# A change to a kernel

A Trainium2 kernel in Tile. Each change is traced through the code before it is run; then its result is given, and at the end why.

## The inputs

The reference program's inputs, by name, type and shape:

~~~text
x: float32 [2, 128, 64, 64]
L0_conv_ln1_w: float32 [128]
L0_conv_w_qkv: float32 [640, 128]
L0_conv_w_dw: float32 [640, 1, 3, 3]
L0_conv_temperature: float32 [4, 1, 1]
L0_conv_w_po: float32 [128, 128]
L0_conv_ln2_w: float32 [128]
L0_conv_w_proj: float32 [128, 128]
L0_conv_b_proj: float32 [128]
L1_conv_w2: float32 [128, 128, 1, 3]
L1_conv_p6w: float32 [1, 128, 7, 1]
L1_conv_w7: float32 [128, 1, 1, 5]
L1_conv_w8: float32 [128, 1, 5, 5]
L1_conv_p9w: float32 [1, 1, 7, 128]
L2_conv_kr_w: float32 [32, 32, 64, 33]
L2_conv_kr_x: float32 [32, 32, 64, 33]
L2_conv_kr_y: float32 [32, 32, 64, 33]
L2_conv_kr_z: float32 [32, 32, 64, 33]
L2_conv_ki_w: float32 [32, 32, 64, 33]
L2_conv_ki_x: float32 [32, 32, 64, 33]
L2_conv_ki_y: float32 [32, 32, 64, 33]
L2_conv_ki_z: float32 [32, 32, 64, 33]
L3_conv_wq: float32 [128, 128]
L3_conv_bq: float32 [128]
L3_conv_wk: float32 [128, 128]
L3_conv_bk: float32 [128]
L3_conv_wv: float32 [128, 128]
L3_conv_bv: float32 [128]
~~~

## The kernel

This version passes the check below. Parts that the changes do not touch are left out, as marked.

~~~python
import math
from contextlib import ExitStack
import numpy as np
import concourse.bass as bass
import concourse.tile as tile
from concourse import mybir
from concourse._compat import with_exitstack
F32 = mybir.dt.float32
AF = mybir.ActivationFunctionType
ALU = mybir.AluOpType
AX = mybir.AxisListType
PSUM = bass.MemoryType.PSUM
B, C, H, W = 2, 128, 64, 64
S = H * W
CH = 512
NCH = S // CH
ROWS = CH // W
NQT = S // 128
# ... lines 19 to 29 left out
    first = dict(k)
# ... lines 31 to 67 left out
    where, at, parts = {}, 0, []
    for name, a in blocks.items():
        full = np.zeros((128, a.shape[1]), np.float32)
# ... lines 71 to 86 left out
    for n, _ in enumerate(main):
        if n % every == every - 1:
            next(side, None)
    for _ in side:
        pass
def _group_stats(nc, pool, psum_tile, x, cst, eps_t):
    st = pool.tile([128, NCH, 6], F32, tag="gn_st", name="gn_st")
    for c in range(NCH):
        nc.vector.bn_stats(st[:, c, :], x[:, c * CH : (c + 1) * CH])
    mv = pool.tile([128, 2], F32, tag="gn_mv", name="gn_mv")
    nc.vector.bn_aggr(mv, st)
    pm = psum_tile()
    nc.tensor.matmul(pm[:, 0:1], cst["group"], mv[:, 0:1], start=True, stop=True)
    mean = pool.tile([128, 1], F32, tag="gn_mean", name="gn_mean")
    nc.vector.tensor_copy(mean, pm[:, 0:1])
    d = pool.tile([128, 1], F32, tag="gn_d", name="gn_d")
    nc.vector.tensor_sub(d, mv[:, 0:1], mean)
    e = pool.tile([128, 1], F32, tag="gn_e", name="gn_e")
    nc.vector.scalar_tensor_tensor(e, d, d, mv[:, 1:2], ALU.mult, ALU.add)
    pv = psum_tile()
    nc.tensor.matmul(pv[:, 0:1], cst["group"], e, start=True, stop=True)
    sd = pool.tile([128, 1], F32, tag="gn_sd", name="gn_sd")
    nc.scalar.activation(sd, pv[:, 0:1], AF.Sqrt, bias=eps_t)
    rstd = pool.tile([128, 1], F32, tag="gn_rstd", name="gn_rstd")
    nc.vector.reciprocal(rstd, sd)
    return mean, rstd
def _normalized(nc, out, x, mean, rstd):
    nc.vector.tensor_scalar(out, x, mean, rstd, ALU.subtract, ALU.mult)
# ... lines 115 to 123 left out
    pm = pool.tile([128, nh, NQT, NCH], F32, tag="max_part", name="max_part")
# ... lines 125 to 129 left out
                ps = ps_pool.tile([128, 2, CH], F32, tag="sp", name="ps_max")
# ... lines 131 to 143 left out
        pt = ps_pool.tile([128, 2, CH], F32, tag="sp", name="ps_maxt")
# ... lines 145 to 150 left out
def _attn_pass(nc, p_pool, ps_pool, acc_pool, blocks, q, k, values, hs, d, nh, done):
    waiting = []
    acc = [None]
    def multiply(qb, kt, p, w):
        if kt == 0 and p == 0:
            acc[0] = acc_pool.tile([128, CH], F32, tag="acc", name="ps_acc")
        for jj in range(2):
            r = hs * (p + jj)
            nc.tensor.matmul(
                acc[0][r : r + hs, :],
                values(kt, p + jj),
                w[:, jj, :],
                start=(kt == 0),
                stop=(kt == NQT - 1),
            )
        if kt == NQT - 1 and p + 2 == nh:
            done(qb, acc[0])
    for qb in range(NCH):
        qm = blocks[qb % len(blocks)]
        _own_rows(nc, qm, q, slice(qb * CH, (qb + 1) * CH), hs, d + 1, nh)
        for kt in range(NQT):
            for p in range(0, nh, 2):
                ps = ps_pool.tile([128, 2, CH], F32, tag="sp", name="ps_s")
# ... lines 174 to 183 left out
                waiting.append((qb, kt, p, w))
                if len(waiting) > 1:
                    multiply(*waiting.pop(0))
# ... lines 187 to 191 left out
def _layer0_general(ctx, tc, X, a, cst, eps5):
    nc = tc.nc
    HS, D, NH = 64, 32, 2
    one = ctx.enter_context(tc.tile_pool(name="l0_one", bufs=1))
    small = ctx.enter_context(tc.tile_pool(name="l0_small", bufs=2))
    spp = ctx.enter_context(tc.tile_pool(name="l0_sp", bufs=3, space=PSUM))
    accp = ctx.enter_context(tc.tile_pool(name="l0_acc", bufs=2, space=PSUM))
    def sp():
        return spp.tile([128, 2, CH], F32, tag="sp", name="ps_sp")
    def acc():
        return accp.tile([128, CH], F32, tag="acc", name="ps_acc")
    ident = cst["ident"]
    w_po = one.tile([128, 128], F32, name="w_po")
# ... lines 205 to 207 left out
    ln1 = _col(nc, one, a["L0_conv_ln1_w"], "ln1")
    ln2 = _col(nc, one, a["L0_conv_ln2_w"], "ln2")
    b_pr = _col(nc, one, a["L0_conv_b_proj"], "b_pr")
    temp = one.tile([128, 1], F32, name="temp")
# ... lines 212 to 215 left out
    wc = one.tile([128, 9, 5 * C], F32, name="wc")
    with tc.tile_pool(name="l0_w", bufs=2) as wp:
        w_qkv = wp.tile([128, 5 * C], F32, name="w_qkv", bufs=1)
        nc.sync.dma_start(w_qkv, a["L0_conv_w_qkv"])
        for t in range(9):
            w_dw = wp.tile([128, 5 * C], F32, name="w_dw")
# ... lines 222 to 225 left out
    vt = one.tile([128, NQT, 2, 3, 32], F32, name="vt")
# ... lines 227 to 233 left out
    def inverse_std(pool, y):
        pc = acc()
        nc.tensor.matmul(pc, cst["center"], y, start=True, stop=True)
        sq = pool.tile([128, CH], F32, tag="ch", name="sq")
        nc.scalar.activation(sq, pc, AF.Square)
        pv = acc()
        nc.tensor.matmul(pv, cst["mean"], sq, start=True, stop=True)
        sd = pool.tile([128, CH], F32, tag="ch", name="sd")
        nc.scalar.activation(sd, pv, AF.Sqrt, bias=eps5)
        r = pool.tile([128, CH], F32, tag="ch", name="r")
        nc.vector.reciprocal(r, sd)
        return r
    def convolved(xn, grp, c):
        ps = acc()
        out = ps.rearrange("p (h w) -> p h w", w=W)
        for t in range(9):
            nc.tensor.matmul(
                out,
                wc[:, t, grp * C : (grp + 1) * C],
                xn[:, c * ROWS + t // 3 : (c + 1) * ROWS + t // 3, t % 3 : t % 3 + W],
                start=(t == 0),
                stop=(t == 8),
            )
        return ps
    def top(t):
        return _max_pass(nc, small, spp, ident, max_blocks, qs[t], ks[t], HS, D, NH)
    def inverse_norm(pool, ss, name):
        n = pool.tile([128, 1], F32, tag=name, name=name)
        nc.vector.tensor_reduce(n, ss, AX.X, ALU.add)
        nc.scalar.activation(n, n, AF.Sqrt)
        nc.vector.tensor_scalar_max(n, n, 1e-12)
        nc.vector.reciprocal(n, n)
        return n
    for b in range(B):
        x = X[:, b, :]
        with tc.tile_pool(name="l0_xn", bufs=1) as xp, tc.tile_pool(name="l0_ch", bufs=5) as cp:
            mean, rstd = _group_stats(nc, small, acc, x, cst, eps5)
            xn = xp.tile([128, H + 2, W + 2], F32, name="xn")
# ... lines 272 to 276 left out
                g = cp.tile([128, CH], F32, tag="ch", name="g")
# ... lines 278 to 287 left out
            ss = small.tile([128, 4, NCH], F32, tag="ss", name="ss")
# ... lines 289 to 291 left out
                    junk = cp.tile([128, CH], F32, tag="ch", name="junk")
# ... lines 293 to 302 left out
            sc = small.tile([128, 1], F32, tag="sc", name="sc")
# ... lines 304 to 311 left out
            def channels_and_values():
                gram = sp()
                for c in range(NCH):
                    raw = cp.tile([128, 2, CH], F32, tag="ch2", name="raw", bufs=2)
                    for n, grp in ((0, 3), (1, 4)):
                        ps = convolved(xn, grp, c)
                        junk = cp.tile([128, CH], F32, tag="ch", name="junk")
# ... lines 319 to 321 left out
                    tok = cp.tile([128, 2, CH], F32, tag="ch2", name="tok", bufs=2)
# ... lines 323 to 343 left out
                g2 = small.tile([128, 128], F32, tag="g2", name="g2", bufs=1)
                nc.vector.tensor_scalar_mul(g2, gram[:, 0, :128], nk2)
                pt = sp()
# ... lines 347 to 358 left out
                a2 = small.tile([128, 128], F32, tag="a2", name="a2", bufs=1)
# ... lines 360 to 364 left out
                for c in range(NCH):
                    ps = convolved(xn, 2, c)
                    v = cp.tile([128, CH], F32, tag="ch", name="v")
                    nc.scalar.copy(v, ps)
                    yield
                    po = acc()
                    nc.tensor.matmul(po, a2, v, start=True, stop=True)
                    nc.scalar.copy(o[:, c * CH : (c + 1) * CH], po)
                    pt = sp()
# ... lines 374 to 384 left out
        with tc.tile_pool(name="l0_p", bufs=3) as pp, tc.tile_pool(name="l0_fin", bufs=5) as cp:
            q_blocks = _zero_blocks(nc, cp, 2, NH, CH, "q_block")
            def attend(t):
                def values(kt, j):
                    return vt[:, kt, t, j : j + 2, :].rearrange("p a d -> p (a d)")
                def done(qb, ac):
                    cols = slice(qb * CH, (qb + 1) * CH)
                    rec = cp.tile([128, CH], F32, tag="ch", name="rec")
# ... lines 393 to 396 left out
                    o1 = cp.tile([128, CH], F32, tag="ch", name="o1")
                    rows = slice(64 * t, 64 * t + 64)
# ... lines 399 to 411 left out
            for c in range(NCH):
                cols = slice(c * CH, (c + 1) * CH)
                ps = acc()
                nc.tensor.matmul(ps, w_po, o[:, cols], start=True, stop=True)
                y = cp.tile([128, CH], F32, tag="ch", name="y")
                nc.scalar.copy(y, ps)
                r = inverse_std(cp, y)
                yn = cp.tile([128, CH], F32, tag="ch", name="yn")
# ... lines 420 to 424 left out
def _layer1(ctx, tc, X, a, cst, eps5):
    nc = tc.nc
    one = ctx.enter_context(tc.tile_pool(name="l1_one", bufs=1))
    two = ctx.enter_context(tc.tile_pool(name="l1_two", bufs=2))
    psp = ctx.enter_context(tc.tile_pool(name="l1_ps", bufs=4, space=PSUM))
    pcp = ctx.enter_context(tc.tile_pool(name="l1_pc", bufs=1, space=PSUM))
    ident = cst["ident"]
    def bank():
        return psp.tile([128, CH], F32, tag="bank", name="ps_bank")
    w2 = one.tile([128, 3, C], F32, name="w2")
# ... lines 435 to 448 left out
    for b in range(B):
        x = X[:, b, :]
        xi = x.rearrange("p (h w) -> p h w", w=W)
        mean, rstd = _group_stats(nc, two, bank, x, cst, eps5)
# ... lines 453 to 463 left out
        for u in range(0, 32, 4):
# ... lines 465 to 467 left out
            pt = bank()
# ... lines 469 to 480 left out
        for c in range(NCH):
            ps = bank()
            pv = ps.rearrange("p (h w) -> p h w", w=W)
# ... lines 484 to 518 left out
        for c in range(NCH):
            ps = bank()
            pv = ps.rearrange("p (h w) -> p h w", w=W)
# ... lines 522 to 537 left out
            cols = slice(c * CH, (c + 1) * CH)
            nc.vector.tensor_add(x[:, cols], ps, x[:, cols])
@with_exitstack
def _layer2(ctx, tc, X, a, cst, src, eps5):
    nc = tc.nc
    one = ctx.enter_context(tc.tile_pool(name="l2_one", bufs=1))
    wpool = ctx.enter_context(tc.tile_pool(name="l2_w", bufs=3))
    two = ctx.enter_context(tc.tile_pool(name="l2_two", bufs=2))
    psp = ctx.enter_context(tc.tile_pool(name="l2_ps", bufs=2, space=PSUM))
    ident = cst["ident"]
# ... lines 548 to 551 left out
    for b in range(B):
        x = X[:, b, :]
        mean, rstd = _group_stats(nc, two, bank, x, cst, eps5)
        for w0 in range(0, W, 4):
# ... lines 556 to 559 left out
            pt = bank()
# ... lines 561 to 566 left out
            gt = two.tile([128, 256], F32, name="gt")
# ... lines 568 to 583 left out
    for f0 in range(0, H, FROWS):
# ... lines 585 to 599 left out
        for pair in range(0, FROWS, 2):
            e = two.tile([128, 2, FW, 4, B, 3], F32, name="e")
            for fl in range(2):
                fh = f0 + pair + fl
                m = min(fh, H - fh)
                for b in range(B):
                    pt = bank()
# ... lines 607 to 613 left out
                    yt = two.tile([128, CH], F32, name="yt")
# ... lines 615 to 647 left out
        for b in range(B):
            pt = bank()
# ... lines 650 to 660 left out
            pq = bank()
            for gq in range(FROWS):
                nc.tensor.matmul(
                    pq[:, gq * 128 : (gq + 1) * 128],
# ... lines 665 to 669 left out
            for gq in range(FROWS):
                fh = f0 + gq
                dst = z[:, b, :, :, min(fh, H - fh)].rearrange("p w c -> p c w")
                got = pq[:, gq * 128 : (gq + 1) * 128].rearrange("p (c w) -> p c w", c=2)
# ... lines 674 to 677 left out
    for b in range(B):
        xi = X[:, b, :].rearrange("p (h w) -> p h w", w=W)
        for w0 in range(0, W, 4):
            pt = bank()
            for i in range(4):
                nc.tensor.transpose(
                    pt[: 2 * FH, i * 128 : (i + 1) * 128],
                    z[:, b, w0 + i, :, :].rearrange("p c f -> p (c f)"),
                    ident,
                )
            zt = two.tile([2 * FH, 4, 128], F32, name="zt")
            nc.scalar.copy(zt.rearrange("p i c -> p (i c)"), pt[: 2 * FH, :])
            po = bank()
            for i in range(4):
                nc.tensor.matmul(
                    po[:, i * H : (i + 1) * H], zt[:, i, :], k["inv_h"], start=True, stop=True
                )
            dst = xi[:, :, w0 : w0 + 4].rearrange("p h w -> p w h")
            nc.vector.tensor_add(dst, po[:, : 4 * H].rearrange("p (w h) -> p w h", w=4), dst)
@with_exitstack
def _layer3_general(ctx, tc, X, a, cst, src, out, eps5):
    nc = tc.nc
    HS, D, NH = 32, 16, 4
    SCALE = 1.0 / math.sqrt(C)
    one = ctx.enter_context(tc.tile_pool(name="l3_one", bufs=1))
    qkp = ctx.enter_context(tc.tile_pool(name="l3_qk", bufs=2))
    two = ctx.enter_context(tc.tile_pool(name="l3_two", bufs=2))
    pp = ctx.enter_context(tc.tile_pool(name="l3_p", bufs=3))
    spp = ctx.enter_context(tc.tile_pool(name="l3_sp", bufs=3, space=PSUM))
    accp = ctx.enter_context(tc.tile_pool(name="l3_acc", bufs=2, space=PSUM))
    ident = cst["ident"]
    k3 = _load_consts(nc, one, src, 2)
    def sp():
        return spp.tile([128, 2, CH], F32, tag="sp", name="ps_sp")
# ... lines 712 to 722 left out
    nc.sync.dma_start(bv, a["L3_conv_bv"].to_broadcast([128, 192]))
    max_blocks = _zero_blocks(nc, one, 3, NH, 128, "max_block")
    q_blocks = _zero_blocks(nc, one, 2, NH, CH, "q_block")
    def normalized(b):
        x = X[:, b, :]
        mean, rstd = _group_stats(nc, two, lambda: sp()[:, 0, :], x, cst, eps5)
        g = one.tile([128, S], F32, tag="g", name="g")
        for c in range(NCH):
            cols = slice(c * CH, (c + 1) * CH)
            _normalized(nc, g[:, cols], x[:, cols], mean, rstd)
        return g
    def queries_keys(g, t):
        q = qkp.tile([128, S], F32, tag="q", name="q")
        k = qkp.tile([128, S], F32, tag="k", name="k")
        for c in range(NCH):
            cols = slice(c * CH, (c + 1) * CH)
            ps = sp()
            nc.tensor.matmul(ps[:, 0, :], wq[:, t, :], g[:, cols], start=True, stop=True)
            nc.tensor.matmul(ps[:, 1, :], wk[:, t, :], g[:, cols], start=True, stop=True)
            nc.vector.tensor_scalar(
                q[:, cols], ps[:, 0, :], bq[:, t : t + 1], SCALE, ALU.add, ALU.mult
            )
            nc.vector.tensor_scalar_add(k[:, cols], ps[:, 1, :], bk[:, t : t + 1])
        return q, k
    def all_values(g):
        vt = one.tile([128, NQT, 4, 3, 16], F32, tag="vt", name="vt")
        for kt in range(0, NQT, 4):
            ps = sp()
            for i in range(4):
                got = ps[:, i // 2, (i % 2) * 192 : (i % 2 + 1) * 192]
                nc.tensor.matmul(
                    got, g[:, (kt + i) * 128 : (kt + i + 1) * 128], wv, start=True, stop=True
                )
            for i in range(4):
                got = ps[:, i // 2, (i % 2) * 192 : (i % 2 + 1) * 192]
                to = vt[:, kt + i].rearrange("p g a d -> p (g a d)")
                nc.vector.tensor_add(to, got, bv)
        return vt
    def attend(b, t, q, k, vt):
        rows = slice(64 * t, 64 * t + 64)
        def values(kt, j):
            i = j % 2
            return vt[:, kt, 2 * t + j // 2, i : i + 2, :].rearrange("p a d -> p (a d)")
        def done(qb, ac):
            cols = slice(qb * CH, (qb + 1) * CH)
            u = two.tile([128, CH], F32, tag="ch", name="u", bufs=4)
            nc.vector.tensor_copy(u, ac)
            ps = sp()
            nc.tensor.matmul(ps[rows, 0, :], k3["sel_out"], u, start=True, stop=True)
            nc.tensor.matmul(ps[rows, 1, :], k3["sel_sum"], u, start=True, stop=True)
            rec = two.tile([128, CH], F32, tag="ch", name="rec", bufs=4)
            nc.vector.reciprocal(rec[rows, :], ps[rows, 1, :])
            o = two.tile([128, CH], F32, tag="ch", name="o", bufs=4)
            nc.vector.tensor_mul(o[rows, :], ps[rows, 0, :], rec[rows, :])
            nc.vector.tensor_add(o[rows, :], o[rows, :], X[rows, b, cols])
            nc.sync.dma_start(out[b, rows, cols], o[rows, :])
        return _attn_pass(
            nc, pp, spp, accp, q_blocks, q, k, values, HS, D, NH, done
        )
    def top(q, k):
        return _max_pass(nc, two, spp, ident, max_blocks, q, k, HS, D, NH)
    g = normalized(0)
    qk = [queries_keys(g, 0)]
    for _ in top(*qk[0]):
        pass
    for b in range(B):
        vt = all_values(g)
        qk.append(queries_keys(g, 1))
        _weave(attend(b, 0, *qk[-2], vt), top(*qk[-1]), 1)
        if b + 1 < B:
            g = normalized(b + 1)
            qk.append(queries_keys(g, 0))
            _weave(attend(b, 1, *qk[-2], vt), top(*qk[-1]), 1)
        else:
            for _ in attend(b, 1, *qk[-1], vt):
                pass
LIMIT = 60.0
def _attn_four(nc, p_pool, ps_pool, q, k, multiply):
    waiting = []
    for qb in range(NCH):
        for kt in range(NQT):
            ps = [ps_pool.tile([128, 2, CH], F32, tag="sp", name="ps_s") for _ in range(2)]
            for j in range(4):
                rows = slice(32 * j, 32 * j + 32)
                nc.tensor.matmul(
                    ps[j // 2][:, j % 2, :],
                    k[rows, kt * 128 : (kt + 1) * 128],
                    q[rows, qb * CH : (qb + 1) * CH],
                    start=True,
                    stop=True,
                )
            w = []
            for p in range(2):
                w.append(p_pool.tile([128, 2, CH], F32, tag="weights", name="weights"))
                nc.scalar.activation(w[p], ps[p], AF.Exp)
            waiting.append((qb, kt, w))
            if len(waiting) > 1:
                multiply(*waiting.pop(0))
            yield
    for x in waiting:
        multiply(*x)
    yield
def _all_ones_blocks(nc, pool):
    t = pool.tile([128, 128], F32, name="head_sum")
    nc.gpsimd.memset(t, 0.0)
# ... lines 828 to 839 stand in the diff
    def sp():
        return spp.tile([128, 2, CH], F32, tag="sp", name="ps_sp")
# ... lines 842 to 847 stand in the diff
    nc.sync.dma_start(w_pr, a["L0_conv_w_proj"])
    ln1 = _col(nc, one, a["L0_conv_ln1_w"], "ln1")
    ln2 = _col(nc, one, a["L0_conv_ln2_w"], "ln2")
    b_pr = _col(nc, one, a["L0_conv_b_proj"], "b_pr")
    temp = one.tile([128, 1], F32, name="temp")
    for h in range(4):
        nc.sync.dma_start(
# ... lines 855 to 970 stand in the diff
            nc.vector.tensor_scalar(
                lg[hh, :], pt[hh, 0, hh], nq2[hh, :], temp[hh, :], ALU.mult, ALU.mult
            )
        nm = small.tile([128, 1], F32, tag="nm2", name="nm2")
        nc.vector.tensor_reduce(nm, lg, AX.X, ALU.max, negate=True)
        sm = small.tile([128, 1], F32, tag="sm2", name="sm2")
        nc.scalar.activation(lg, lg, AF.Exp, bias=nm, accum_out=sm)
        nc.vector.reciprocal(sm, sm)
        a2 = small.tile([128, 128], F32, tag="a2", name="a2", bufs=1)
        nc.gpsimd.memset(a2, 0.0)
# ... lines 981 to 1038 stand in the diff
    SCALE = 1.0 / math.sqrt(C)
    one = ctx.enter_context(tc.tile_pool(name="f3_one", bufs=1))
    qkp = ctx.enter_context(tc.tile_pool(name="f3_qk", bufs=2))
    two = ctx.enter_context(tc.tile_pool(name="f3_two", bufs=2))
    pp = ctx.enter_context(tc.tile_pool(name="f3_p", bufs=6))
    spp = ctx.enter_context(tc.tile_pool(name="f3_sp", bufs=3, space=PSUM))
    accp = ctx.enter_context(tc.tile_pool(name="f3_acc", bufs=2, space=PSUM))
    k3 = _load_consts(nc, one, src, 2)
    def sp():
        return spp.tile([128, 2, CH], F32, tag="sp", name="ps_sp")
    wq = one.tile([128, 2, 128], F32, name="wq")
    nc.sync.dma_start(wq, a["L3_conv_wq"])
    wk = one.tile([128, 2, 128], F32, name="wk")
    nc.sync.dma_start(wk, a["L3_conv_wk"])
    wv = one.tile([128, 192], F32, name="wv")
    nc.sync.dma_start(wv, a["L3_conv_wv"])
    bq = one.tile([128, 2], F32, name="bq")
    nc.sync.dma_start(bq, a["L3_conv_bq"])
    bk = one.tile([128, 2], F32, name="bk")
    nc.sync.dma_start(bk, a["L3_conv_bk"])
    bv = one.tile([128, 192], F32, name="bv")
    nc.sync.dma_start(bv, a["L3_conv_bv"].to_broadcast([128, 192]))
    head_sum = _all_ones_blocks(nc, one)
    def normalized(b):
        x = X[:, b, :]
        mean, rstd = _group_stats(nc, two, lambda: sp()[:, 0, :], x, cst, eps5)
        g = one.tile([128, S], F32, tag="g", name="g")
        for c in range(NCH):
            cols = slice(c * CH, (c + 1) * CH)
            _normalized(nc, g[:, cols], x[:, cols], mean, rstd)
        return g
    def queries_keys(g, b, t):
        q = qkp.tile([128, S], F32, tag="q", name="q")
        k = qkp.tile([128, S], F32, tag="k", name="k")
        for c in range(NCH):
            cols = slice(c * CH, (c + 1) * CH)
            ps = sp()
            nc.tensor.matmul(ps[:, 0, :], wq[:, t, :], g[:, cols], start=True, stop=True)
            nc.tensor.matmul(ps[:, 1, :], wk[:, t, :], g[:, cols], start=True, stop=True)
            nc.vector.tensor_scalar(
                q[:, cols], ps[:, 0, :], bq[:, t : t + 1], SCALE, ALU.add, ALU.mult
            )
            nc.vector.tensor_scalar_add(k[:, cols], ps[:, 1, :], bk[:, t : t + 1])
        mq = two.tile([128, 1], F32, tag="mq", name="mq")
        nc.vector.tensor_reduce(mq, q, AX.X, ALU.max, apply_absolute_value=True)
        mk = two.tile([128, 1], F32, tag="mk", name="mk")
        nc.vector.tensor_reduce(mk, k, AX.X, ALU.max, apply_absolute_value=True)
        nc.vector.tensor_mul(mq, mq, mk)
        ps = sp()
        nc.tensor.matmul(ps[:, 0, 0:1], head_sum, mq, start=True, stop=True)
        n = 1 + 2 * b + t
        nc.vector.tensor_copy(worst[:, n : n + 1], ps[:, 0, 0:1])
        return q, k
    def all_values(g):
        vt = one.tile([128, NQT, 4, 3, 16], F32, tag="vt", name="vt")
        for kt in range(0, NQT, 4):
            ps = sp()
            for i in range(4):
                got = ps[:, i // 2, (i % 2) * 192 : (i % 2 + 1) * 192]
                nc.tensor.matmul(
                    got, g[:, (kt + i) * 128 : (kt + i + 1) * 128], wv, start=True, stop=True
                )
            for i in range(4):
                got = ps[:, i // 2, (i % 2) * 192 : (i % 2 + 1) * 192]
                to = vt[:, kt + i].rearrange("p g a d -> p (g a d)")
                nc.vector.tensor_add(to, got, bv)
        return vt
    def attend(b, t, q, k, vt):
        rows = slice(64 * t, 64 * t + 64)
        acc = [None]
        def multiply(qb, kt, w):
            if kt == 0:
                acc[0] = accp.tile([128, CH], F32, tag="acc", name="ps_acc")
            for j in range(4):
                i = j % 2
                nc.tensor.matmul(
                    acc[0][32 * j : 32 * j + 32, :],
                    vt[:, kt, 2 * t + j // 2, i : i + 2, :].rearrange("p a d -> p (a d)"),
                    w[j // 2][:, i, :],
                    start=(kt == 0),
                    stop=(kt == NQT - 1),
                )
            if kt == NQT - 1:
                done(qb, acc[0])
        def done(qb, ac):
            cols = slice(qb * CH, (qb + 1) * CH)
            u = two.tile([128, CH], F32, tag="ch", name="u", bufs=4)
            nc.vector.tensor_copy(u, ac)
            ps = sp()
            nc.tensor.matmul(ps[rows, 0, :], k3["sel_out"], u, start=True, stop=True)
            nc.tensor.matmul(ps[rows, 1, :], k3["sel_sum"], u, start=True, stop=True)
            rec = two.tile([128, CH], F32, tag="ch", name="rec", bufs=4)
            nc.vector.reciprocal(rec[rows, :], ps[rows, 1, :])
            o = two.tile([128, CH], F32, tag="ch", name="o", bufs=4)
            nc.vector.tensor_mul(o[rows, :], ps[rows, 0, :], rec[rows, :])
            nc.vector.tensor_add(o[rows, :], o[rows, :], X[rows, b, cols])
            nc.sync.dma_start(out[b, rows, cols], o[rows, :])
        return _attn_four(nc, pp, spp, q, k, multiply)
    for b in range(B):
        g = normalized(b)
        vt = all_values(g)
        for t in range(2):
            q, k = queries_keys(g, b, t)
            for _ in attend(b, t, q, k, vt):
                pass
def _inputs(tc, keep, a):
    nc = tc.nc
    X = keep.tile([128, B, S], F32, name="X")
    for b in range(B):
        for i in range(4):
            cols = slice(i * (S // 4), (i + 1) * (S // 4))
            nc.sync.dma_start(X[:, b, cols], a["x"][b, :, cols])
    cst = _load_consts(nc, keep, a["consts0"], 0)
    eps5 = keep.tile([128, 1], F32, name="eps5")
    nc.vector.memset(eps5, 1e-5)
    return X, cst, eps5
@with_exitstack
def _general(ctx, tc, a, out):
    keep = ctx.enter_context(tc.tile_pool(name="g_keep", bufs=1))
    X, cst, eps5 = _inputs(tc, keep, a)
    _layer0_general(tc, X, a, cst, eps5)
    _layer1(tc, X, a, cst, eps5)
    _layer2(tc, X, a, cst, a["consts1"], eps5)
    _layer3_general(tc, X, a, cst, a["consts2"], out, eps5)
@with_exitstack
def kernel_body(ctx, tc, a, out):
    nc = tc.nc
    flagp = ctx.enter_context(tc.tile_pool(name="flag", bufs=1))
    within = flagp.tile([1, 1], mybir.dt.int32, name="within")
    with tc.tile_pool(name="keep", bufs=1) as keep:
        X, cst, eps5 = _inputs(tc, keep, a)
        worst = keep.tile([128, 1 + 2 * B], F32, name="worst")
        _layer0(tc, X, a, cst, eps5, worst)
        _layer1(tc, X, a, cst, eps5)
        _layer2(tc, X, a, cst, a["consts1"], eps5)
        _layer3(tc, X, a, cst, a["consts2"], out, eps5, worst)
        with tc.tile_pool(name="flag_ps", bufs=1, space=PSUM) as fp:
            most = keep.tile([128, 1], F32, name="most")
            nc.vector.tensor_reduce(most, worst, AX.X, ALU.max)
            pt = fp.tile([1, 128], F32, name="ps_most")
            nc.tensor.transpose(pt, most, cst["ident"])
            top = keep.tile([1, 1], F32, name="top")
            nc.vector.tensor_reduce(top, pt, AX.X, ALU.max)
# ... lines 1182 to 1185 left out
def _laid_out(inputs):
    get = {k: np.asarray(v) for k, v in inputs.items()}
    a = {"x": get["x"].reshape(B, C, S)}
# ... lines 1189 to 1191 left out
    for k in ("w_qkv", "w_po", "w_proj"):
        a[f"L0_conv_{k}"] = get[f"L0_conv_{k}"].T
    a["L0_conv_w_dw"] = get["L0_conv_w_dw"].reshape(5 * C, 9).T
    a["L1_conv_w2"] = get["L1_conv_w2"].reshape(C, C, 3).transpose(1, 2, 0)
    a["L1_conv_p6w"] = get["L1_conv_p6w"].reshape(C, 7)
    a["L1_conv_w7"] = get["L1_conv_w7"].reshape(C, 5)
    a["L1_conv_w8"] = get["L1_conv_w8"].reshape(C, 25)
    a["L1_conv_p9w"] = get["L1_conv_p9w"].reshape(1, 7 * C)
    for part in "ri":
        for n in "wxyz":
            a[f"L2_conv_k{part}_{n}"] = get[f"L2_conv_k{part}_{n}"]
    for n in "qk":
        w = np.zeros((C, 8, 32), np.float32)
        w[:, :, :16] = get[f"L3_conv_w{n}"].T.reshape(C, 8, 16)
        bias = np.zeros((8, 32), np.float32)
# ... lines 1207 to 1212 left out
    bias = np.ones((4, 3, 16), np.float32)
    bias[:, ::2] = get["L3_conv_bv"].reshape(4, 2, 16)
    a["L3_conv_wv"], a["L3_conv_bv"] = w.reshape(C, 192), bias.reshape(1, 192)
    for i, (array, _) in enumerate(_CONSTS):
# ... lines 1217 to 1233 left out
~~~

## The check

Each version is built for the chip and then run in the instruction-level simulator with its race detector on. The run must end, and the outputs must be finite and agree with the reference within bounds. A version can fail by a data race, a semaphore race, a deadlock, NaN or inf, wrong values, a read of memory that it has not written, or a refusal by the build. The simulator fills memory that was never written with NaN and refuses most reads of bytes that still belong to an earlier tile. Tile gives a tile its slot at its first write; tiles of one tag take their slots in the order in which the code first writes them, while other ready work may be reordered; a deadlock over slots is found when the kernel is built.

## Change 1, to the kernel above

~~~diff
--- before.py
+++ after.py
@@ -828,12 +828,35 @@
     for j in range(4):
         nc.gpsimd.memset(t[32 * j : 32 * j + 32, 32 * j : 32 * j + 32], 1.0)
     return t
+BLOCKS = [(0, 16, 0, 15), (14, 16, 15, 14), (28, 16, 29, 14), (42, 16, 43, 14), (56, 8, 57, 7)]
+def _power(nc, pool, out, x, least, add, exponent):
+    nc.vector.tensor_scalar(out, x, least, add, ALU.max, ALU.add)
+    nc.gpsimd.tensor_tensor(out, out, exponent.to_broadcast(list(out.shape)), ALU.pow)
+def _group_stats_pow(nc, pool, psum_tile, x, cst, mhalf):
+    st = pool.tile([128, NCH, 6], F32, tag="gn_st", name="gn_st")
+    for c in range(NCH):
+        nc.vector.bn_stats(st[:, c, :], x[:, c * CH : (c + 1) * CH])
+    mv = pool.tile([128, 2], F32, tag="gn_mv", name="gn_mv")
+    nc.vector.bn_aggr(mv, st)
+    pm = psum_tile()
+    nc.tensor.matmul(pm[:, 0:1], cst["group"], mv[:, 0:1], start=True, stop=True)
+    mean = pool.tile([128, 1], F32, tag="gn_mean", name="gn_mean")
+    nc.vector.tensor_copy(mean, pm[:, 0:1])
+    d = pool.tile([128, 1], F32, tag="gn_d", name="gn_d")
+    nc.vector.tensor_sub(d, mv[:, 0:1], mean)
+    e = pool.tile([128, 1], F32, tag="gn_e", name="gn_e")
+    nc.vector.scalar_tensor_tensor(e, d, d, mv[:, 1:2], ALU.mult, ALU.add)
+    pv = psum_tile()
+    nc.tensor.matmul(pv[:, 0:1], cst["group"], e, start=True, stop=True)
+    rstd = pool.tile([128, 1], F32, tag="gn_rstd", name="gn_rstd")
+    _power(nc, pool, rstd, pv[:, 0:1], 0.0, 1e-5, mhalf)
+    return mean, rstd
 @with_exitstack
 def _layer0(ctx, tc, X, a, cst, eps5, worst):
     nc = tc.nc
     one = ctx.enter_context(tc.tile_pool(name="f0_one", bufs=1))
     small = ctx.enter_context(tc.tile_pool(name="f0_small", bufs=2))
-    cp = ctx.enter_context(tc.tile_pool(name="f0_ch", bufs=5))
+    cp = ctx.enter_context(tc.tile_pool(name="f0_ch", bufs=4))
     pp = ctx.enter_context(tc.tile_pool(name="f0_p", bufs=6))
     spp = ctx.enter_context(tc.tile_pool(name="f0_sp", bufs=3, space=PSUM))
     accp = ctx.enter_context(tc.tile_pool(name="f0_acc", bufs=2, space=PSUM))
@@ -842,6 +865,12 @@
     def acc():
         return accp.tile([128, CH], F32, tag="acc", name="ps_acc")
     ident = cst["ident"]
+    mhalf = one.tile([128, 1], F32, name="mhalf")
+    nc.vector.memset(mhalf, -0.5)
+    w_qkv = one.tile([128, 5 * C], F32, name="w_qkv")
+    nc.sync.dma_start(w_qkv, a["L0_conv_w_qkv"])
+    w_dw = one.tile([9, 5 * C], F32, name="w_dw")
+    nc.sync.dma_start(w_dw, a["L0_conv_w_dw"])
     w_po = one.tile([128, 128], F32, name="w_po")
     nc.sync.dma_start(w_po, a["L0_conv_w_po"])
     w_pr = one.tile([128, 128], F32, name="w_pr")
@@ -855,116 +884,199 @@
             temp[32 * h : 32 * h + 32, :], a["L0_conv_temperature"][h].to_broadcast([32, 1])
         )
     nc.vector.tensor_scalar_mul(worst[:, 0:1], temp, -32.0)
-    nc.vector.scalar_tensor_tensor(
-        worst[:, 0:1], temp, 32.0, worst[:, 0:1], ALU.mult, ALU.max
-    )
+    nc.vector.scalar_tensor_tensor(worst[:, 0:1], temp, 32.0, worst[:, 0:1], ALU.mult, ALU.max)
     ones = one.tile([128, 32], F32, name="ones")
     nc.gpsimd.memset(ones, 1.0)
-    wc = one.tile([128, 9, 5 * C], F32, name="wc")
-    with tc.tile_pool(name="f0_w", bufs=2) as wp:
-        w_qkv = wp.tile([128, 5 * C], F32, name="w_qkv", bufs=1)
-        nc.sync.dma_start(w_qkv, a["L0_conv_w_qkv"])
+    wd = one.tile([128, 5, 9], F32, name="wd")
+    pw = acc()
+    for g in range(5):
+        nc.tensor.transpose(pw[:, g * 9 : g * 9 + 9], w_dw[:, g * C : (g + 1) * C], ident[:9, :9])
+    nc.vector.tensor_copy(wd.rearrange("p g t -> p (g t)"), pw[:, :45])
+    dq = one.tile([128, 9, C], F32, name="dq")
+    for t in range(9):
+        nc.vector.tensor_scalar_mul(dq[:, t, :], ident, wd[:, 0, t : t + 1])
+    pads = [one.tile([128, 17, W + 2], F32, name=f"pad{i}") for i in range(4)]
+    for p in pads:
+        nc.gpsimd.memset(p, 0.0)
+    turn = [0]
+    q1 = one.tile([128, S], F32, name="q1")
+    k1 = one.tile([128, S], F32, name="k1")
+    v = one.tile([128, S], F32, name="v")
+    vt = one.tile([128, NQT, C], F32, name="vt")
+    xn = one.tile([128, S], F32, name="xn")
+    def pointwise(grp, blk):
+        a0, n, o0, _ = BLOCKS[blk]
+        pad = pads[turn[0] % len(pads)]
+        turn[0] += 1
+        ps = sp()
+        for i in range(0, n, ROWS):
+            nc.tensor.matmul(
+                ps[:, i // ROWS, :],
+                w_qkv[:, grp * C : (grp + 1) * C],
+                xn[:, (a0 + i) * W : (a0 + i + ROWS) * W],
+                start=True,
+                stop=True,
+            )
+        r0 = a0 - (o0 - 1)
+        if blk == 0:
+            nc.gpsimd.memset(pad[:, 0, :], 0.0)
+        if blk == len(BLOCKS) - 1:
+            nc.gpsimd.memset(pad[:, n, :], 0.0)
+        nc.scalar.copy(
+            pad[:, r0 : r0 + n, 1 : W + 1],
+            ps.rearrange("p k (h w) -> p (k h) w", w=W)[:, :n, :],
+        )
+        return pad
+    def depthwise(grp, blk, pad, out):
+        on = BLOCKS[blk][3]
         for t in range(9):
-            w_dw = wp.tile([128, 5 * C], F32, name="w_dw")
-            nc.scalar.dma_start(w_dw, a["L0_conv_w_dw"][t : t + 1, :].to_broadcast([128, 5 * C]))
-            nc.vector.tensor_mul(wc[:, t, :], w_qkv, w_dw)
-    def inverse_std(pool, y):
-        pc = acc()
-        nc.tensor.matmul(pc, cst["center"], y, start=True, stop=True)
-        sq = pool.tile([128, CH], F32, tag="ch", name="sq")
-        nc.scalar.activation(sq, pc, AF.Square)
-        pv = acc()
-        nc.tensor.matmul(pv, cst["mean"], sq, start=True, stop=True)
-        sd = pool.tile([128, CH], F32, tag="ch", name="sd")
-        nc.scalar.activation(sd, pv, AF.Sqrt, bias=eps5)
-        r = pool.tile([128, CH], F32, tag="ch", name="r")
-        nc.vector.reciprocal(r, sd)
-        return r
-    def convolved(xn, grp, c):
-        ps = acc()
-        out = ps.rearrange("p (h w) -> p h w", w=W)
-        for t in range(9):
-            nc.tensor.matmul(
-                out,
-                wc[:, t, grp * C : (grp + 1) * C],
-                xn[:, c * ROWS + t // 3 : (c + 1) * ROWS + t // 3, t % 3 : t % 3 + W],
-                start=(t == 0),
-                stop=(t == 8),
-            )
-        return ps
-    def inverse_norm(pool, ss, name):
-        n = pool.tile([128, 1], F32, tag=name, name=name)
+            win = pad[:, t // 3 : t // 3 + on, t % 3 : t % 3 + W]
+            if t == 0:
+                nc.vector.tensor_scalar_mul(out, win, wd[:, grp, 0:1])
+            else:
+                nc.vector.scalar_tensor_tensor(
+                    out, win, wd[:, grp, t : t + 1], out, ALU.mult, ALU.add
+                )
+            yield
+    def rows_of(t, blk):
+        _, _, o0, on = BLOCKS[blk]
+        return t[:, o0 * W : (o0 + on) * W].rearrange("p (h w) -> p h w", w=W)
+    def squares(t, at):
+        junk = cp.tile([128, 2 * CH], F32, tag="junk", name="junk", bufs=1)
+        n = t.free_size()
+        nc.scalar.activation(junk[:, :n], t, AF.Square, accum_out=at)
+    def inverse_norm(ss, name):
+        n = small.tile([128, 1], F32, tag=name, name=name)
         nc.vector.tensor_reduce(n, ss, AX.X, ALU.add)
-        nc.scalar.activation(n, n, AF.Sqrt)
-        nc.vector.tensor_scalar_max(n, n, 1e-12)
-        nc.vector.reciprocal(n, n)
+        _power(nc, small, n, n, 1e-24, 0.0, mhalf)
         return n
-    for b in range(B):
+    def layer_norm(y):
+        st = small.tile([128, 4, 6], F32, tag="ln_st", name="ln_st")
+        mv = small.tile([128, 4, 2], F32, tag="ln_mv", name="ln_mv")
+        for t in range(4):
+            nc.vector.bn_stats(st[:, t, :], y[:, t, :])
+        for t in range(4):
+            nc.vector.bn_aggr(mv[:, t, :], st[:, t, :])
+        r = small.tile([128, 4], F32, tag="ln_r", name="ln_r")
+        _power(nc, small, r, mv[:, :, 1], 0.0, 1e-5, mhalf)
+        out = cp.tile([128, 4, C], F32, tag="ch", name="ln_out")
+        nc.vector.tensor_mul(out, y, r.unsqueeze(2).to_broadcast([128, 4, C]))
+        return out
+    def normalize(b):
         x = X[:, b, :]
-        q1 = one.tile([128, S], F32, name="q1")
-        k1 = one.tile([128, S], F32, name="k1")
-        vt = one.tile([128, NQT, C], F32, name="vt")
-        o = one.tile([128, S], F32, name="o")
-        mean, rstd = _group_stats(nc, small, acc, x, cst, eps5)
-        xn = one.tile([128, H + 2, W + 2], F32, name="xn")
-        nc.gpsimd.memset(xn[:, 0, :], 0.0)
-        nc.gpsimd.memset(xn[:, H + 1, :], 0.0)
-        nc.gpsimd.memset(xn[:, 1 : H + 1, 0:1], 0.0)
-        nc.gpsimd.memset(xn[:, 1 : H + 1, W + 1 : W + 2], 0.0)
+        mean, rstd = _group_stats_pow(nc, small, lambda: sp()[:, 0, :], x, cst, mhalf)
+        yield
         for c in range(NCH):
+            cols = slice(c * CH, (c + 1) * CH)
             g = cp.tile([128, CH], F32, tag="ch", name="g")
-            _normalized(nc, g, x[:, c * CH : (c + 1) * CH], mean, rstd)
-            r = inverse_std(cp, g)
-            nc.vector.scalar_tensor_tensor(
-                xn[:, 1 + c * ROWS : 1 + (c + 1) * ROWS, 1 : W + 1],
-                g.rearrange("p (h w) -> p h w", w=W),
-                ln1,
-                r.rearrange("p (h w) -> p h w", w=W),
-                ALU.mult,
-                ALU.mult,
-            )
-        ss = small.tile([128, 4, NCH], F32, tag="ss", name="ss")
-        for n, to in ((0, q1), (1, k1)):
-            for c in range(NCH):
-                ps = convolved(xn, n, c)
-                junk = cp.tile([128, CH], F32, tag="ch", name="junk")
-                nc.scalar.activation(junk, ps, AF.Square, accum_out=ss[:, n, c : c + 1])
-                nc.vector.tensor_copy(to[:, c * CH : (c + 1) * CH], ps)
-        nq = inverse_norm(small, ss[:, 0, :], "nq1")
-        nk = inverse_norm(small, ss[:, 1, :], "nk1")
+            _normalized(nc, g, x[:, cols], mean, rstd)
+            ps = sp()
+            for t in range(4):
+                nc.tensor.transpose(
+                    ps[:, 0, t * 128 : (t + 1) * 128], g[:, t * 128 : (t + 1) * 128], ident
+                )
+            gt = layer_norm(ps[:, 0, :].rearrange("p (t c) -> p t c", t=4))
+            for t in range(4):
+                nc.tensor.transpose(ps[:, 1, t * 128 : (t + 1) * 128], gt[:, t, :], ident)
+            nc.scalar.mul(xn[:, cols], ps[:, 1, :], ln1)
+            yield
+    def queries_keys(ss):
+        for blk, (_, _, o0, on) in enumerate(BLOCKS):
+            pq = pointwise(0, blk)
+            pk = pointwise(1, blk)
+            for n, r0 in enumerate(range(0, on, ROWS)):
+                rn = min(ROWS, on - r0)
+                ps = acc()
+                for t in range(9):
+                    nc.tensor.matmul(
+                        ps[:, : rn * W].rearrange("p (h w) -> p h w", w=W),
+                        dq[:, t, :],
+                        pq[:, r0 + t // 3 : r0 + t // 3 + rn, t % 3 : t % 3 + W],
+                        start=(t == 0),
+                        stop=(t == 8),
+                    )
+                i = 2 * blk + n
+                squares(ps[:, : rn * W], ss[:, 0, i : i + 1])
+                nc.scalar.copy(q1[:, (o0 + r0) * W : (o0 + r0 + rn) * W], ps[:, : rn * W])
+            for _ in depthwise(1, blk, pk, rows_of(k1, blk)):
+                pass
+            squares(k1[:, o0 * W : (o0 + on) * W], ss[:, 1, blk : blk + 1])
+            yield
+    def scale_queries(ss):
+        nq = inverse_norm(ss[:, 0, : 2 * len(BLOCKS) - 1], "nq1")
+        nk = inverse_norm(ss[:, 1, : len(BLOCKS)], "nk1")
         sc = small.tile([128, 1], F32, tag="sc", name="sc")
         nc.vector.scalar_tensor_tensor(sc, nq, nk, temp, ALU.mult, ALU.mult)
-        nc.vector.tensor_scalar_mul(q1, q1, sc)
-        gram = sp()
-        for c in range(NCH):
-            raw = cp.tile([128, 2, CH], F32, tag="ch2", name="raw", bufs=2)
-            for n, grp in ((0, 3), (1, 4)):
-                ps = convolved(xn, grp, c)
-                junk = cp.tile([128, CH], F32, tag="ch", name="junk")
-                nc.scalar.activation(junk, ps, AF.Square, accum_out=ss[:, 2 + n, c : c + 1])
-                nc.vector.tensor_copy(raw[:, n, :], ps)
-            tok = cp.tile([128, 2, CH], F32, tag="ch2", name="tok", bufs=2)
-            pt = sp()
+        for c in range(0, NCH, 2):
+            cols = slice(c * CH, (c + 2) * CH)
+            nc.vector.tensor_scalar_mul(q1[:, cols], q1[:, cols], sc)
+    ready = [0]
+    def values(blks):
+        for blk in blks:
+            pad = pointwise(2, blk)
+            yield from depthwise(2, blk, pad, rows_of(v, blk))
+            _, _, o0, on = BLOCKS[blk]
+            upto = (o0 + on) * W // 128
+            ps = sp()
+            first, n = ready[0], upto - ready[0]
+            for t in range(n):
+                nc.tensor.transpose(
+                    ps[:, t // 4, t % 4 * 128 : (t % 4 + 1) * 128],
+                    v[:, (first + t) * 128 : (first + t + 1) * 128],
+                    ident,
+                )
+            nc.scalar.copy(
+                vt[:, first:upto, :],
+                ps.rearrange("p k (t c) -> p (k t) c", c=C)[:, :n, :],
+            )
+            ready[0] = upto
+            yield
+    def channel_attention(ss, w2):
+        gram = small.tile([128, 128], F32, tag="gram", name="gram", bufs=1)
+        for blk, (_, _, o0, on) in enumerate(BLOCKS):
+            qk = cp.tile([128, 2, 15 * W], F32, tag="qk2", name="qk2", bufs=1)
             for n in range(2):
-                for t in range(4):
-                    nc.tensor.transpose(
-                        pt[:, n, t * 128 : (t + 1) * 128], raw[:, n, t * 128 : (t + 1) * 128], ident
+                pad = pointwise(3 + n, blk)
+                yield from depthwise(
+                    3 + n, blk, pad, qk[:, n, : on * W].rearrange("p (h w) -> p h w", w=W)
+                )
+                squares(qk[:, n, : on * W], ss[:, 2 + n, blk : blk + 1])
+            todo = [(t, min(128, on * W - t)) for t in range(0, on * W, 128)]
+            for t0 in range(0, len(todo), 4):
+                ps = sp()
+                some = todo[t0 : t0 + 4]
+                for n in range(2):
+                    for i, (t, m) in enumerate(some):
+                        nc.tensor.transpose(
+                            ps[:m, n, i * 128 : (i + 1) * 128], qk[:, n, t : t + m], ident
+                        )
+                tok = cp.tile([128, 2, CH], F32, tag="tok", name="tok", bufs=1)
+                full = sum(m == 128 for _, m in some)
+                if full:
+                    nc.scalar.copy(tok[:, :, : full * 128], ps[:, :, : full * 128])
+                for i, (t, m) in enumerate(some[full:], full):
+                    nc.scalar.copy(
+                        tok[:m, :, i * 128 : (i + 1) * 128], ps[:m, :, i * 128 : (i + 1) * 128]
                     )
-            nc.scalar.copy(tok, pt)
-            for t in range(4):
-                nc.tensor.matmul(
-                    gram[:, 0, :128],
-                    tok[:, 1, t * 128 : (t + 1) * 128],
-                    tok[:, 0, t * 128 : (t + 1) * 128],
-                    start=(c == 0 and t == 0),
-                    stop=(c == NCH - 1 and t == 3),
-                )
-        nq2 = inverse_norm(small, ss[:, 2, :], "nq2")
-        nk2 = inverse_norm(small, ss[:, 3, :], "nk2")
-        g2 = small.tile([128, 128], F32, tag="g2", name="g2", bufs=1)
-        nc.vector.tensor_scalar_mul(g2, gram[:, 0, :128], nk2)
+                pg = sp()
+                for i, (t, m) in enumerate(some):
+                    nc.tensor.matmul(
+                        pg[:, 0, :128],
+                        tok[:m, 1, i * 128 : (i + 1) * 128],
+                        tok[:m, 0, i * 128 : (i + 1) * 128],
+                        start=(i == 0),
+                        stop=(i == len(some) - 1),
+                    )
+                if blk == 0 and t0 == 0:
+                    nc.vector.tensor_copy(gram, pg[:, 0, :128])
+                else:
+                    nc.vector.tensor_add(gram, pg[:, 0, :128], gram)
+                yield
+        nq2 = inverse_norm(ss[:, 2, : len(BLOCKS)], "nq2")
+        nk2 = inverse_norm(ss[:, 3, : len(BLOCKS)], "nk2")
+        nc.vector.tensor_scalar_mul(gram, gram, nk2)
         pt = sp()
-        nc.tensor.transpose(pt[:, 0, :128], g2, ident)
+        nc.tensor.transpose(pt[:, 0, :128], gram, ident)
         lg = small.tile([128, 32], F32, tag="lg", name="lg")
         for h in range(4):
             hh = slice(32 * h, 32 * h + 32)
@@ -981,58 +1093,80 @@
         for h in range(4):
             hh = slice(32 * h, 32 * h + 32)
             nc.vector.tensor_scalar_mul(a2[hh, hh], lg[hh, :], sm[hh, :])
-        for c in range(NCH):
-            ps = convolved(xn, 2, c)
-            v = cp.tile([128, CH], F32, tag="ch", name="v")
-            nc.scalar.copy(v, ps)
-            po = acc()
-            nc.tensor.matmul(po, a2, v, start=True, stop=True)
-            nc.vector.tensor_copy(o[:, c * CH : (c + 1) * CH], po)
-            pt = sp()
-            for t in range(4):
-                nc.tensor.transpose(
-                    pt[:, 0, t * 128 : (t + 1) * 128], v[:, t * 128 : (t + 1) * 128], ident
-                )
-            nc.scalar.copy(
-                vt[:, 4 * c : 4 * c + 4, :], pt[:, 0, :].rearrange("p (t d) -> p t d", t=4)
-            )
-        accs = [None, None]
-        def multiply(qb, kt, w):
-            if kt == 0:
-                accs[:] = [acc(), acc()]
-            for n in range(2):
-                for j in range(4):
-                    rows = slice(32 * j, 32 * j + 32)
-                    nc.tensor.matmul(
-                        accs[n][rows, :],
-                        ones if n else vt[:, kt, rows],
-                        w[j // 2][:, j % 2, :],
-                        start=(kt == 0),
-                        stop=(kt == NQT - 1),
-                    )
-            if kt == NQT - 1:
-                cols = slice(qb * CH, (qb + 1) * CH)
-                u = cp.tile([128, CH], F32, tag="ch", name="u")
-                nc.vector.tensor_copy(u, accs[0])
-                rec = cp.tile([128, CH], F32, tag="ch", name="rec")
-                nc.vector.tensor_copy(rec, accs[1])
-                nc.vector.reciprocal(rec, rec)
-                nc.vector.tensor_mul(u, u, rec)
-                nc.vector.tensor_add(o[:, cols], o[:, cols], u)
-        for _ in _attn_four(nc, pp, spp, q1, k1, multiply):
-            pass
+        yield
+        pt = sp()
+        nc.tensor.transpose(pt[:, 0, :128], a2, ident)
+        a2t = small.tile([128, 128], F32, tag="a2t", name="a2t", bufs=1)
+        nc.vector.tensor_copy(a2t, pt[:, 0, :128])
+        nc.tensor.matmul(pt[:, 1, :128], a2t, w_po, start=True, stop=True)
+        nc.vector.tensor_copy(w2, pt[:, 1, :128])
+        yield
+    accs = [None, None]
+    def multiply(qb, kt, w):
+        assert kt < ready[0]
+        if kt == 0:
+            accs[:] = [acc(), acc()]
+        for n in range(2):
+            for j in range(4):
+                rows = slice(32 * j, 32 * j + 32)
+                nc.tensor.matmul(
+                    accs[n][rows, :],
+                    ones if n else vt[:, kt, rows],
+                    w[j // 2][:, j % 2, :],
+                    start=(kt == 0),
+                    stop=(kt == NQT - 1),
+                )
+        if kt == NQT - 1:
+            cols = slice(qb * CH, (qb + 1) * CH)
+            u = cp.tile([128, CH], F32, tag="ch", name="u")
+            nc.vector.tensor_copy(u, accs[0])
+            rec = cp.tile([128, CH], F32, tag="ch", name="rec")
+            nc.vector.tensor_copy(rec, accs[1])
+            nc.vector.reciprocal(rec, rec)
+            nc.vector.tensor_mul(q1[:, cols], u, rec)
+    def finish(b, w2):
+        x = X[:, b, :]
         for c in range(NCH):
             cols = slice(c * CH, (c + 1) * CH)
-            ps = acc()
-            nc.tensor.matmul(ps, w_po, o[:, cols], start=True, stop=True)
-            y = cp.tile([128, CH], F32, tag="ch", name="y")
-            nc.scalar.copy(y, ps)
-            r = inverse_std(cp, y)
+            ps = sp()
+            for t in range(4):
+                tok = slice(c * CH + t * 128, c * CH + (t + 1) * 128)
+                y = ps[:, 0, t * 128 : (t + 1) * 128]
+                nc.tensor.matmul(y, q1[:, tok], w_po, start=True, stop=False)
+                nc.tensor.matmul(y, v[:, tok], w2, start=False, stop=True)
+            yt = layer_norm(ps[:, 0, :].rearrange("p (t c) -> p t c", t=4))
+            for t in range(4):
+                nc.tensor.transpose(ps[:, 1, t * 128 : (t + 1) * 128], yt[:, t, :], ident)
             yn = cp.tile([128, CH], F32, tag="ch", name="yn")
-            nc.vector.scalar_tensor_tensor(yn, y, ln2, r, ALU.mult, ALU.mult)
+            nc.scalar.mul(yn, ps[:, 1, :], ln2)
             pz = acc()
             nc.tensor.matmul(pz, w_pr, yn, start=True, stop=True)
             nc.vector.scalar_tensor_tensor(x[:, cols], pz, b_pr, x[:, cols], ALU.add, ALU.add)
+            yield
+    def run(gen):
+        for _ in gen:
+            pass
+    def chain(*gens):
+        for g in gens:
+            yield from g
+    run(normalize(0))
+    for b in range(B):
+        ss = small.tile([128, 4, 2 * len(BLOCKS)], F32, tag="ss", name="ss")
+        w2 = small.tile([128, 128], F32, tag="w2", name="w2", bufs=1)
+        ready[0] = 0
+        run(queries_keys(ss))
+        scale_queries(ss)
+        run(values((0, 1)))
+        side = [values((2, 3, 4)), channel_attention(ss, w2)]
+        if b + 1 < B:
+            side.append(normalize(b + 1))
+        side = chain(*side)
+        for n, _ in enumerate(_attn_four(nc, pp, spp, q1, k1, multiply)):
+            next(side, None)
+            if n < 32:
+                next(side, None)
+        run(side)
+        run(finish(b, w2))
 @with_exitstack
 def _layer3(ctx, tc, X, a, cst, src, out, eps5, worst):
     nc = tc.nc
~~~

### Trace

1. Hunks in order.
   - Helpers: `BLOCKS`, `_power` (VectorE, then GpSimd `pow`), `_group_stats_pow`. `cp` goes from 5 to 4 buffers.
   - Setup: `mhalf`, `w_qkv`, a 9-partition `w_dw`, `wd`, `dq`, four `pads`, and persistent `q1`, `k1`, `v`, `vt`, `xn`. `wc` and `o` go.
   - Body: generators `normalize`, `queries_keys`, `values`, `channel_attention`, using tags `junk`, `qk2`, `tok` (one slot each), `ch` (four), `sp` (three slots of two banks) and `acc` (two banks).
   - Tail: `a2t`, `w2`, a multiply that writes `q1`, `finish`, and the interleaving loop.

2. Space. `one`: `w_qkv` 2560, `w_dw` 2560, `w_po` and `w_pr` 1024, `ones` 128, `wd` 192, `dq` 4608, pads 4 × 4488 = 17952, five 16384-byte tensors = 81920, and small columns near 160. That is about 111100 bytes. `cp`: 4 × 2048 + 4096 + 7680 + 4096 = 24064. `pp`: 6 × 4096 = 24576. `small` is near 4200. `X` is 32768. The constants are left out in part; four 128-column matrices would be 2048. The sum is near 199000 against about 212992 usable. PSUM: 3 × 2 + 2 = 8 banks, exactly full.

3. `_power` operands. `nc.gpsimd.tensor_tensor(out, out, exponent...)` must stay out of PSUM. The calls give `rstd`, `n` and `r`, all from `small`; only the VectorE line reads `pv[:, 0:1]` in PSUM. The Trainium skill bars GpSimd from PSUM alone, and no PSUM operand reaches it. The base is max(x, 0) + 1e-5, or max(x, 1e-24), so it is positive and no NaN arises. Whether GpSimd takes `pow` the Trainium skill does not say; this stays a residual risk.

4. Weights. `w_dw` is [9, 640]; `_laid_out` gives `reshape(5 * C, 9).T`, which matches. The transpose of `w_dw[:, g * C : (g + 1) * C]` gives [128, 9] at columns 9g to 9g+8, and the copy reads exactly the 45 written. `dq[:, t, :]` is a diagonal, so as stationary operand it scales each channel by its tap.

5. Padding rows. Block 0: a0 = 0, o0 = 0, so r0 = 1. Pad rows 1 to 16 hold image rows 0 to 15, row 0 is zeroed, and 15 outputs read pad rows 0 to 16, within 17. Block 1: r0 = 14 − 14 = 0; rows 14 to 29 give outputs 15 to 28. Block 3: rows 42 to 57 give 43 to 56. Block 4: n = 8, pad rows 0 to 7 hold 56 to 63, and `pad[:, n, :]` zeroes row 8; 7 outputs read rows 0 to 8. The counts 15 + 14 × 3 + 7 give 64. Could side columns go stale? The copy writes only `1 : W + 1`, so the first memset's zeros stay.

6. Unwritten PSUM in `pointwise`. In block 4 only bank 0 of `ps` is written. The copy takes `[:, :n, :]` with n = 8, that is 8 × 64 = 512 elements, all in bank 0. It closes.

7. Sums in `ss`. For queries, `i = 2 * blk + n` gives 0 to 7 for blocks 0 to 3. Block 4 has on = 7, so one trip, i = 8. The reduction takes `: 2 * len(BLOCKS) - 1`, columns 0 to 8. Keys and the channel parts use columns 0 to 4 and reduce five. No unwritten column is read. `junk` has 1024 columns and the largest use is 960.

8. `values` and the assertion. `upto` is 7, 14, 21, 28, 32, so n is 7, 7, 7, 7, 4. For n = 7, slices 0 to 6 of `ps` are written and `[:, :n, :]` reads those. Is `assert kt < ready[0]` met? After blocks 0 and 1, `ready` is 14. Each later block takes nine depthwise yields and one more, so the 10th, 20th and 30th `next` make it 21, 28, 32. Key tile 14 is multiplied in attention trip n = 15, after 30 calls. Tile 21 comes later still. It holds with room.

9. Slots and deadlock. `accs` keeps both `acc` banks for a whole query block, so any `acc()` in side work would block. The side generators `values`, `channel_attention` and `normalize` call only `sp()`; `normalize` passes `lambda: sp()[:, 0, :]`. `queries_keys` and `finish` use `acc()` but run outside the attention loop. New accumulators follow the `u` and `rec` copies in code. For `sp`, each side tile is evacuated before its generator yields; within `channel_attention`, `ps` is last read by the `tok` copies before `pg` is used. `ch` holds `u`, `rec`, `g`, `ln_out`, `yn`, each last read before later same-tag writes need its slot. `weights` needs four of six. No slot waits on an instruction later in code than its waiter.

10. Reuse of `q1`. `nc.vector.tensor_mul(q1[:, cols], u, rec)` overwrites the queries. `multiply` for (qb, 31) is called in the trip (qb + 1, 0), or for the last block after the loops, after every score matmul of qb has been traced, and the next block, if any, reads other columns. Tile orders the write after the reads.

11. `xn` and `v`. In the chain `normalize(b + 1)` comes after the last `pointwise` of batch b, so its writes follow those reads. `v` is rewritten only after `finish(b, w2)`, which follows `run(side)`. The 140 or so side yields fit in 256 + 32 calls.

12. `channel_attention` shapes. on = 15: 960 columns, seven full pieces and one of 64. Second group: `full` is 3, then a 64-partition piece; matmul reads `tok[:64, ...]`. on = 14: groups of 4 and 3. on = 7: 3 full and one of 64. Nothing beyond `m` is read. `pg` begins with `start=(i == 0)` and ends with the group, and `gram` is set only at block 0, t0 = 0, then added to.

13. Algebra of `w2`. Before: w_poᵀ·a2ᵀ·v, from `matmul(po, a2, v)`. Now stationary `a2t` gives a2·w_po, and `matmul(y, v[:, tok], w2)` gives vᵀ·a2·w_po, the transpose of the former. With q1ᵀ·w_po this equals the old sum, token-major.

14. Accumulation in `finish`. Four groups share a bank, each start then accumulate. The Trainium skill says a starting matmul clears the bank's bits but not its data; each pair is complete before the next start in program order, and PE matmuls keep issue order. Could the scheduler split a pair? All eight touch one bank of one tile, so their order is tracked.

15. `layer_norm`. The old form multiplies uncentered `y` by the inverse deviation; the new one does too, with variance over 128 free channels. `tensor_mul(out, y, r...)` has one PSUM input, which is legal. `ps[:, 1]` is another bank than the statistics' `ps[:, 0]`. `nc.scalar.mul` takes `ln1` as a per-partition scale, which ACTIVATE supports.

16. Forecast: no printed line fails. The riskiest new access is the in-place `q1` write during attention, closed by the one-trip delay and disjoint columns in step 10; the tightest resource is `acc`, closed by side work using only `sp()`. The remaining doubt is builder acceptance of GpSimd `pow` and the broadcast helpers. A pass is expected.

Verdict before the run: it passes the check (chance of passing: 78 in 100).

### Result

The version passed the check. It also gave the right result on a Trainium2 chip.

## Why change 1 passed

A near version deadlocked:

~~~text
DeadlockException: Deadlock detected!
Tile ps_acc_2894 (needed by I-2895, InstMatmult from kernel.py::842) is waiting for a slot of tag 'acc' of pool 'f0_acc' (bufs=2); all of that tag's slots are held by ps_acc_2804, ps_acc_2805.
If the tiles on a line above must be live at the same time, raise bufs= for their tag or give some of them another tag.
  line 1364, in kernel: with tile.TileContext(nc) as tc:
~~~

From that version to this one:

~~~diff
--- before.py
+++ after.py
@@ -965,5 +965,5 @@
     def normalize(b):
         x = X[:, b, :]
-        mean, rstd = _group_stats_pow(nc, small, acc, x, cst, mhalf)
+        mean, rstd = _group_stats_pow(nc, small, lambda: sp()[:, 0, :], x, cst, mhalf)
         yield
         for c in range(NCH):
@@ -1004,5 +1004,5 @@
             yield
     def scale_queries(ss):
-        nq = inverse_norm(ss[:, 0, : 2 * len(BLOCKS)], "nq1")
+        nq = inverse_norm(ss[:, 0, : 2 * len(BLOCKS) - 1], "nq1")
         nk = inverse_norm(ss[:, 1, : len(BLOCKS)], "nk1")
         sc = small.tile([128, 1], F32, tag="sc", name="sc")
~~~

`accs[:] = [acc(), acc()]` takes both `acc` slots and keeps them until `kt == NQT - 1`, so side work must not ask for `acc` while attention runs. `normalize(b + 1)` is such side work. The chain yields 30 times from `values` and 101 from `channel_attention`, so its first step is call 132, at attention trip 99 (query block 3, `kt` 3). The accumulators of that block, first used in trip 97, are then still live.

In the near version `_group_stats_pow` got `acc`. `ps_acc_2894` is its first statistics tile: the message puts the waiting matmul at `kernel.py::842`, and counted from the diff's line numbers that is the `pm` matmul of `_group_stats_pow`. The message names no source line for the holders, but at that point `accs` holds both slots of the tag, and the consecutive numbers `ps_acc_2804` and `ps_acc_2805` fit `[acc(), acc()]`. The cycle follows from the rule stated under the check, that tiles of one tag are first written in code order: `mean` waits for `acc`, the `sp` tiles of `normalize` wait for `mean`, later `ps_s` tiles come after those in tag `sp`, and the multiplies that would free `accs` need their scores.

The passing line is `lambda: sp()[:, 0, :]`. The statistics then use `sp`, where each tile is read before the generator yields. The other changed line, in `scale_queries`, touches no slot: with `: 2 * len(BLOCKS)` the near version would also have reduced column 9 of `ss[:, 0]`, which nothing writes, but the deadlock stopped the build first. The build found the near version's deadlock, so nothing of it reached a chip; this version also gave the right result on one.

The trace in hindsight. The forecast was right. Step 9 decided it: it saw that `accs` holds both banks and that `normalize` passes `lambda: sp()[:, 0, :]`, the very line the near version lacked. Step 11 is false in "256 + 32 calls": `_attn_four` yields once more at its end, so there are 257 + 32 = 289 calls. Its count of 140 side yields is exact for batch 0 (batch 1 has 131), so the conclusion stands. Step 14 is right in "so their order is tracked": between two TensorE accesses to one PSUM bank of one tile Tile keeps queue order only, in the order of the code, and the pairs rest on that order. Step 2 took the left-out constants as four matrices. The result settles the doubts of steps 3 and 16 over GpSimd `pow` and the broadcast operands: both were accepted, and the chip run was right.

To carry over. When work is woven into a loop that holds every slot of a PSUM tag across many trips, check each allocator the woven code uses, including one passed in as an argument, and find the trip at which it is first called.
